# A change to a kernel

A Trainium2 kernel in raw Bass. Each change is traced through the code before it is run; then its result is given, and at the end why.

## The inputs

The reference program's inputs, by name, type and shape:

~~~text
x: float32 [3125, 128]
src: int32 [53125]
dst: int32 [53125]
edge_type_16: int32 [53125]
edge_type_32: int32 [53125]
L0_gnn_self_weight: float32 [128, 128]
L0_gnn_bases: float32 [2, 128, 128]
L0_gnn_base_weights: float32 [16, 2]
L1_gnn_basis: float32 [2, 4, 128, 128]
L1_gnn_comp: float32 [2, 32, 4]
L1_gnn_loop_w: float32 [2, 128, 128]
L1_gnn_bias: float32 [2, 128]
L2_gnn_W: float32 [128, 128]
L2_gnn_b: float32 [128]
L3_gnn_Wq: float32 [128, 128]
L3_gnn_bq: float32 [128]
L3_gnn_Wk: float32 [128, 128]
L3_gnn_bk: float32 [128]
L3_gnn_Wv: float32 [128, 128]
L3_gnn_bv: float32 [128]
~~~

## The kernel

This version passes the check below. Parts that the changes do not touch are left out, as marked.

~~~python
import math
from collections import namedtuple
from contextlib import ExitStack
import concourse.bass as bass
from concourse import mybir
F32 = mybir.dt.float32
BF16 = mybir.dt.bfloat16
F16 = mybir.dt.float16
I32 = mybir.dt.int32
ALU = mybir.AluOpType
ACT = mybir.ActivationFunctionType
AX_X = mybir.AxisListType.X
P = 128
N = 3125
E = 53125
D = 128
NT = 25
NP = NT * P
EC = 416
EP = EC * P
R16, R32 = 16, 32
NCO = 10
HEADS, HD = 8, 16
GR = 2
NG = EC // GR
W = 24
BMAX = NP + 8
AGW = BMAX + W
GRING = 40
GP = GRING // GR
SRING = 4
PB = 3
CSTEP = 8
NSTEP = EC // CSTEP
LEAD = 12
LOADS = 32
HALF = NG // 2
RING = 512
SLAB = RING + W
HI_CUT = (0, 13, NT)
KEYS = NT * W
OHS = 4
PAIRS = (NT + 1) // 2
ZLAG = 12
DB = 512
DBLK = math.ceil(NP / DB)
AB = 3
QS = 3
QG = 4
QGROUPS = math.ceil(NT / QG)
DUOS = math.ceil(NT / 2)
KB = 26
CB = EC // KB
QC = 4
NQ = EC // QC
WA = 40
QR = 3
NSW = 164
KRING = 64
KQ = KRING // QC
QRING = 8
OH1 = 5
VRING = 3
OR = 3
AGA = BMAX + WA
T_ROW = KB * (P + 1)
T_FUT = T_ROW + KB * 2 * (CB + 1)
T_TAB = T_FUT + HEADS * (KB + 1)
T_W = T_TAB + NSW * 4
def ready(t, size):
    share = min(1.0, P * (t + 1) / N)
    return min(EP // size, math.ceil((share * E + 5 * math.sqrt(E * share * (1 - share))) / size) + 1)
READY = [ready(t, GR * P) for t in range(NT)]
TILE_AT = {r: t for t, r in enumerate(READY)}
READY4 = [ready(t, QC * P) for t in range(NT)]
POST_AT = [math.ceil(r / 4) + 1 for r in READY4]
PAIR_READY = [READY[min(2 * p + 1, NT - 1)] for p in range(PAIRS)]
def room(b):
    done = sum((r + ZLAG // 2 <= b) or (b >= HALF and r <= HALF) for r in PAIR_READY[:PAIRS - 2])
    return P * 2 * (2 + done) - W
DENSE = sorted((READY[t] + 17 + j, t, j) for t in range(NT) for j in range(DBLK))
DENSE_AT = {}
DENSE_NO = {}
# ... lines 84 to 86 left out
PAD_DST = 4095
LOW = -1.0e30
EPS = 1e-5
C_ID = 0
C_I = C_ID + P
C_REL = C_I + NSW
C_EPS = C_REL + 1
C_ONE = C_EPS + 1
C_SL = C_ONE + P
C_SF = C_SL + P
C_LIM = C_SF + P
C_LIM4 = C_LIM + NG
C_ROOM = C_LIM4 + NQ
C_W = C_ROOM + NG
# ... lines 101 to 120 left out
def pickers():
    import numpy as np
    c = np.zeros((NSTEP, NSTEP // 4, P), np.float32)
    for j in range(NSTEP // 4):
        c[4 * j, j, 0:R16] = 1
        c[4 * j + 1, j, 64:64 + R16] = 1
        c[4 * j + 2, j, R16:R16 + R32] = 1
        c[4 * j + 3, j, 64 + R16:64 + R16 + R32] = 1
    return c.reshape(NSTEP, -1)
def bc(ap, axis, n):
    ap = ap.unsqueeze(axis)
    return ap.broadcast_to([*ap.shape[:axis], n, *ap.shape[axis + 1:]])
Engines = namedtuple("Engines", "sync gpsimd tensor scalar vector")
def program(nc, a, out):
    ctx = ExitStack()
    def sb(name, shape, dt=F32):
        return ctx.enter_context(nc.sbuf_tensor(name, shape, dt))
    def dram(name, shape, dt=F32):
        return nc.dram_tensor(name, shape, dt).ap()
    with ctx:
# ... lines 141 to 151 left out
        XH = sb("XH", [P, 2 * NT, D])
        XA = XH[:, 0:NT]
# ... lines 154 to 156 left out
        s_arr = [ctx.enter_context(nc.semaphore(f"s_arr{k}")) for k in range(GP)]
# ... lines 158 to 162 left out
            def _(sp):
                sums.sync(sp)
                att.sync(sp)
            @block.gpsimd
            def _(pool):
                sums.gpsimd(pool)
                att.gpsimd(pool)
            @block.tensor
            def _(pe):
                sums.tensor(pe)
                att.tensor(pe)
            @block.scalar
            def _(act):
                sums.scalar(act, wiped)
                att.scalar(act)
            @block.vector
            def _(dve):
                att.vector(dve, sums.vector(dve))
class Layer:
    def __init__(self, n, table, places, kind, nb, f0, weights, self_term, bias, x_in, x_out, end):
        self.n, self.table, self.places, self.kind, self.nb, self.f0 = n, table, places, kind, nb, f0
        self.weights, self.self_term, self.bias = weights, self_term, bias
        self.x_in, self.x_out, self.end = x_in, x_out, end
def tables(shared):
    pen = shared[:, 0:T_ROW].rearrange("p (k e) -> p k e", k=KB)
    pen_r = shared[0:1, T_ROW:T_FUT].rearrange("p (k b c) -> p k b c", k=KB, b=2)
    pen_f = shared[0:1, T_FUT:T_TAB].rearrange("p (h k) -> p h k", h=HEADS)
    tab = shared[:, T_TAB:T_W].rearrange("p (s f) -> p s f", f=4)
    return pen, pen_r, pen_f, tab
def sum_layers(nc, ctx, a, d, con, dst_s, base4, n_f, ns_i, XH, idx, shared, cont, s_arr):
    def sb(name, shape, dt=F32):
        return ctx.enter_context(nc.sbuf_tensor(name, shape, dt))
    def psum(name, shape):
        return ctx.enter_context(nc.psum_tensor(name, shape, F32))
    def sem(name):
        return ctx.enter_context(nc.semaphore(name))
# ... lines 199 to 202 left out
    G = sb("G", [P, GRING, D])
# ... lines 204 to 226 left out
    S = sb("S", [P, SRING * GR, 4 * W])
# ... lines 228 to 247 left out
    XA, H = XH[:, 0:NT], XH[:, NT:2 * NT]
# ... lines 249 to 289 left out
    X_C = P
# ... lines 291 to 315 left out
    N_NP, N_LATE, N_SPAN, N_FULL, N_RUNS, N_BAD, N_F, N_NF, N_IT, N_NEG = range(10)
# ... lines 317 to 319 left out
    END = NG + 20
    L = [
# ... lines 322 to 327 left out
    def tile_at(i):
        return TILE_AT.get(i)
    def step_at(i):
        return i // 4 if i % 4 == 0 and 0 <= i // 4 < NSTEP else None
    def pairs_of(l):
        if l.n == 2:
            return []
        return [p for p in range(PAIRS) if (PAIR_READY[p] <= HALF) == (l.n == 0)]
    def pair_slot(l, p):
        return 2 * (PAIR_READY[p] - HALF * l.n) + 4
    def pair_adds(l, p):
        return 2 * (PAIR_READY[p] - HALF * l.n)
    def pair_place(p):
        first = 2 * P * p
        width = min(2 * P, NP - first)
        return slice(first % RING, first % RING + width), slice(first, first + width)
    def pass_end(eng, turn):
        eng.reg_add(turn, turn, 1)
        eng.sem_inc(s_end, 1)
        eng.wait_ge(s_go, eng.snap(turn, min_val=1, max_val=1000))
        eng.nop(nofuse=True)
    def passes(eng, count, turn, body):
        with eng.Fori(0, count):
            body()
            pass_end(eng, turn)
    def loops(eng):
        eng.wait_ge(s_np, 7)
        return eng.value_load(np_i[0:1, 0:1], min_val=1, max_val=200)
    def iterations(eng):
        eng.wait_ge(s_fl, 9)
        return eng.value_load(np_i[0:1, 1:2], min_val=1, max_val=400)
# ... lines 359 to 374 left out
        def store_rows(l, t, region):
            sp.wait_ge(s_done, t + 1)
            sp.dma_start(region[t * P:(t + 1) * P, :], l.x_out[:, t, :]).then_inc(s_st, 16)
        def store_pair(l, p):
            here, there = pair_place(p)
            sp.wait_ge(s_bad, pair_adds(l, p))
            if (n := sum(q % 2 == 1 and q < p for q in pairs_of(l))) > 0:
                sp.wait_ge(s_fold, n)
            sp.dma_start(d["A"][:, :, there].rearrange("s p n -> p s n"), slab[:, :, here]).then_inc(s_ast[p % 2], 16)
        def load_counts(t):
            if t >= AB:
                sp.wait_ge(s_dm, DENSE_NO[t - AB, DBLK - 1] + 1)
            sp.dma_start(A_s[:, t % AB, :], d["A"][t]).then_inc(s_A[t % AB], 16)
        def rows_of(region):
            return region.rearrange("(t p) d -> p t d", p=P)
# ... lines 390 to 424 left out
        def post_body():
            for u in range(DUOS):
                n = min(2, NT - 2 * u)
                rows = d["kv"][2 * u * P:(2 * u + n) * P, :].rearrange("(t p) e -> p t e", p=P)
                sp.wait_ge(s_kv, u + 1)
                sp.dma_start(rows, kv_s[:, u % 3, 0:n, :]).then_inc(s_kvst[u % 3], 16)
            for t in range(NT):
                sp.wait_ge(s_q[5], t // QG + 1)
                sp.dma_start(d["q"][t * P:(t + 1) * P, :], q_p[:, t].rearrange("p s d -> p (s d)")).then_inc(s_qst, 16)
            sp.wait_ge(s_qst, 16 * NT)
# ... lines 435 to 442 left out
    def gpsimd(pool):
# ... lines 444 to 448 left out
        def body(l):
            if l.n == 2:
                pool.wait_ge(s_it, 4)
            for c in range(EC):
                g = c // GR
                if g >= GP and c % (4 * GR) == 0:
                    pool.wait_ge(s_mm, g - GP + 4)
                pool.indirect_dma_start(G[:, c % GRING, :], None, l.table,
                                        bass.IndirectOffsetOnAxis(ap=l.places[:, c:c + 1], axis=0)
                                        ).then_inc(s_arr[g % GP], 16)
        def post_body():
            pool.dma_start(ends[:, 0], a["clast"].partition_broadcast(1)).then_inc(s_rows, 16)
            pool.dma_start(ends[:, 1], a["cfirst"].partition_broadcast(1)).then_inc(s_rows, 16)
            pool.dma_start(bends, a["bends"].partition_broadcast(P)).then_inc(s_rows, 16)
            for c in range(CB):
                pool.dma_start(dT_flat[c * HEADS:(c + 1) * HEADS], a["runs"][c].partition_broadcast(HEADS)).then_inc(s_dT, 16)
            pool.wait_ge(s_rows, 48)
            pool.wait_ge(s_dT, 16 * CB)
        def first_body():
            body(L[0])
            pool.wait_ge(s_np, 7)
            pool.load([count], np_i[0:1, 0:1])
# ... lines 471 to 474 left out
        for k in range(3):
            pool.wait_ge(s_kvst[k], 16 * len(range(k, DUOS, 3)))
        pool.wait_ge(s_pen, KB // 2)
        pool.wait_ge(s_row, 7)
        pool.sem_inc(s_end, 1)
# ... lines 480 to 486 left out
        def coef_pick(s):
            if s > 0:
                pe.wait_ge(s_eq, s)
            pe.matmul(p_a[:], pick_b[:, s // 4 * P:(s // 4 + 1) * P], typ_b[:, s % 4, :], start=True,
                      stop=True).then_inc(s_pick, 1)
        def coef_sum(s, turned):
            pe.wait_ge(s_eq, s + 1)
            if s > 0:
                pe.wait_ge(s_cf, s)
            if turned > 0:
                pe.wait_ge(s_xtc, turned)
            for j in range(4):
                for k in range(3):
                    last = pe.matmul(p_xt[:, X_C + j * 2 * NCO:X_C + (j + 1) * 2 * NCO],
                                     oht[:, s % 2, j * P:(j + 1) * P], wsplit[:, k, :], start=(k == 0), stop=(k == 2))
            last.then_inc(s_cmm, 1)
        def sums(l, g, landed):
            width = l.nb * W
            pe.wait_ge(s_S, g + 1)
            if g >= PB:
                pe.wait_ge(s_added, g - PB + 1)
            pe.wait_ge(s_arr[g % GP], landed[g % GP >= NG % GP] + 16 * GR * (g // GP + 1))
            for k in range(GR):
                c = g * GR + k
                last = pe.matmul(p_g[:, g % PB, 0:width], G[:, c % GRING, :], S[:, c % (SRING * GR), 0:width],
                                 start=(k == 0), stop=(k == GR - 1))
            last.then_inc(s_mm, 1)
        def counts(b, half):
            lo, hi = HI_CUT[half], HI_CUT[half + 1]
            pe.wait_ge(s_hot, 2 * (b + 1))
            if b > 0:
                pe.wait_ge(s_bad, 2 * (b - 1) + half + 1)
            for k in range(GR):
                slot = (b * GR + k) % OHS
                last = pe.matmul(p_d[:, 1 + half, 0:(hi - lo) * W], lows[:, slot, :], keys[:, slot, lo * W:hi * W],
                                 start=(k == 0), stop=(k == GR - 1))
            last.then_inc(s_bmm, 1)
        def transposed(l, t, coefs):
            if t > 0:
                pe.wait_ge(s_xtc, t)
            if coefs > 0:
                pe.wait_ge(s_cf, coefs)
            if l.n == 0 and t == 0:
                pe.wait_ge(s_xin, 16)
            pe.transpose(p_xt[:, 0:D], l.x_in[:, t, :], ident).then_inc(s_xtr, 1)
        def product(l, t):
            pe.wait_ge(s_added, READY[t])
            pe.wait_ge(s_xtc, t + 1)
            if t > 0:
                pe.wait_ge({"res": s_y, "tanh": s_done, "tanh_res": s_tanh}[l.kind], t)
            rows = slice(t * P, (t + 1) * P)
            for b in range(l.nb):
                pe.matmul(p_o[:, 0:D], agg[:, b, rows], l.weights[b], start=(b == 0), stop=False)
            last = pe.matmul(p_o[:, 0:D], xt_s[:, t % 2, :], l.self_term, start=False, stop=(l.bias is None))
            if l.bias is not None:
                last = pe.matmul(p_o[:, 0:D], ones_row, l.bias, start=False, stop=True)
            last.then_inc(s_o, 1)
        def dense(n, t, j):
            cols = slice(j * DB, min((j + 1) * DB, NP))
            width = cols.stop - cols.start
            if j == 0:
                pe.wait_ge(s_q[4], t + 1)
                pe.wait_ge(s_A[t % AB], 16 * (t // AB + 1))
            if n >= 3:
                pe.wait_ge(s_da, n - 2)
            for k in range(QR):
                last = pe.matmul(p_d[:, n % 3, 0:width], q_s[:, t % QS, k, :], A_s[:, t % AB, cols], start=(k == 0),
                                 stop=(k == QR - 1))
            last.then_inc(s_dm, 1)
# ... lines 556 to 580 left out
        def last_product(u):
            if u >= 3:
                pe.wait_ge(s_y0, u - 2)
            for j in range(min(2, NT - 2 * u)):
                t = 2 * u + j
                last = pe.matmul(p_g[:, u % 3, j * D:(j + 1) * D], aggT[:, t * P:(t + 1) * P], w_lin[:], start=True,
                                 stop=True)
            last.then_inc(s_o, 1)
        def last_transposed(u):
            pe.wait_ge(s_done, u + 1)
            if u >= 2:
                pe.wait_ge(s_xtc, u - 1)
            for j in range(min(2, NT - 2 * u)):
                last = pe.transpose((p_xt, p_o)[u % 2][:, j * D:(j + 1) * D], XA[:, 2 * u + j, :], ident)
            last.then_inc(s_xtr, 1)
        def keys_values(u):
            pe.wait_ge(s_xtc, u + 1)
            if u >= 3:
                pe.wait_ge(s_kv, u - 2)
            for j in range(min(2, NT - 2 * u)):
                last = pe.matmul(p_d[:, u % 3, j * 2 * D:(j + 1) * 2 * D], H[:, 2 * u + j, :], w_qkv[:, D:3 * D],
                                 start=True, stop=True)
            last.then_inc(s_pkv, 1)
        def queries(g):
            if g < 3:
                pe.wait_ge(s_kv, DUOS - 2 + g)
            else:
                pe.wait_ge(s_q[0], g - 2)
            for j in range(min(QG, NT - g * QG)):
                last = pe.matmul(p_d[:, (DUOS + g) % 3, j * D:(j + 1) * D], H[:, g * QG + j, :], w_qkv[:, 0:D],
                                 start=True, stop=True)
            last.then_inc(s_pq, 1)
        def post_body():
            last_product(0)
            for u in range(DUOS + 1):
                if u + 1 < DUOS:
                    last_product(u + 1)
                if u >= 1:
                    keys_values(u - 1)
                if u < DUOS:
                    last_transposed(u)
            for g in range(QGROUPS):
                queries(g)
# ... lines 624 to 628 left out
    def scalar(act, wiped):
# ... lines 630 to 638 left out
        def coef_out(s):
            act.wait_ge(s_cmm, s + 1)
            act.activation(coef[:, s * CSTEP:(s + 1) * CSTEP, :].rearrange("p c f -> p (c f)"),
                           p_xt[:, X_C:X_C + CSTEP * NCO], ACT.Copy).then_inc(s_cf, 1)
        def copy_transposed(t, used):
            act.wait_ge(s_xtr, t + 1)
            if t >= 2:
                act.wait_ge(used, t - 1)
            act.activation(xt_s[:, t % 2, :], p_xt[:, 0:D], ACT.Copy).then_inc(s_xtc, 1)
        def tanh(l, t):
            act.wait_ge(s_o, t + 1)
            if l.kind == "tanh":
                act.activation(l.x_out[:, t, :], p_o[:, 0:D], ACT.Tanh).then_inc(s_done, 1)
            else:
                if t >= 2:
                    act.wait_ge(s_y, t - 1)
                act.activation(act_o[:, t % 2, :], p_o[:, 0:D], ACT.Tanh)
                act.activation(act_r[:, t % 2, :], p_o[:, 0:D], ACT.Relu, scale=Z).then_inc(s_tanh, 1)
        def deviation(t):
            act.wait_ge(s_ba, t + 1)
            if t >= 2:
                act.wait_ge(s_rs, t - 1)
            act.activation(std[:, t % 2, :], mv[:, t % 2, 1:2], ACT.Sqrt, bias=con[:, C_EPS:C_EPS + 1],
                           scale=1.0).then_inc(s_std, 1)
        def deviations(u):
            n = min(2, NT - 2 * u)
            two = slice(u % 2 * 2, u % 2 * 2 + n)
            act.wait_ge(s_ba, u + 1)
            if u >= 2:
                act.wait_ge(s_rs, u - 1)
            act.activation(std[:, two, 0], mv[:, two, 1], ACT.Sqrt, bias=con[:, C_EPS:C_EPS + 1], scale=1.0).then_inc(s_std, 1)
        def last_copy(u):
            n = min(2, NT - 2 * u)
            act.wait_ge(s_xtr, u + 1)
            act.activation(H[:, 2 * u:2 * u + n, :].rearrange("p t d -> p (t d)"), (p_xt, p_o)[u % 2][:, 0:n * D],
                           ACT.Copy).then_inc(s_xtc, 1)
        def wipe(k):
            for ap in wiped:
                n = ap.shape[1]
                act.activation(ap[:, k * n // DUOS:(k + 1) * n // DUOS],
                               bc(con[:, C_ONE:C_ONE + 1], 2, (k + 1) * n // DUOS - k * n // DUOS)[:, 0], ACT.Copy,
                               scale=0.0).then_inc(s_wipe, 1)
        def chunk_tables(n):
            two = pen[:, 2 * n:2 * n + 2]
            act.wait_ge(s_tab, n + 1)
            act.activation(two, two, ACT.Copy, scale=-LOW, bias=LOW).then_inc(s_pen, 1)
        def part(g, k):
            tiles = slice(g * QG, min((g + 1) * QG, NT))
            act.wait_ge(s_q[2 * k], g + 1)
            act.activation(q_p[:, tiles, k, :], q_f[:, g % 3, 0:tiles.stop - tiles.start, :],
                           ACT.Copy).then_inc(s_q[2 * k + 1], 1)
# ... lines 690 to 703 left out
        def post_body():
            for u in range(DUOS):
# ... lines 706 to 708 left out
                for n in (2 * u - 14, 2 * u - 13):
                    if u >= 7:
                        chunk_tables(n)
            for n in range(2 * DUOS - 14, KB // 2):
                chunk_tables(n)
            for i in range(QGROUPS + 2):
# ... lines 715 to 718 left out
        act.wait_ge(s_ball, 16)
        act.activation(b_q, b_q, ACT.Copy, scale=float(HD) ** -0.5).then_inc(s_bq, 1)
        act.activation(agg[:].rearrange("p b n -> p (b n)"), bc(con[:, C_ONE:C_ONE + 1], 2, 4 * AGW)[:, 0], ACT.Copy,
                       scale=0.0).then_inc(s_clr, 1)
        passes(act, npass, turn, lambda: sums_body(L[1]))
# ... lines 724 to 726 left out
    def vector(dve):
# ... lines 728 to 730 left out
        dve.tensor_tensor(rel_0[:].rearrange("p (g k) -> p g k", k=GR), dst_s[:].rearrange("p (g k) -> p g k", k=GR),
                          bc(base_b[:], 2, GR), ALU.subtract).then_inc(s_prep, 1)
        dve.tensor_tensor(span_r[:, 0], last_b, base_b[:], ALU.subtract).then_inc(s_prep, 1)
        dve.wait_ge(s_prep, 2)
# ... lines 735 to 823 left out
        def coef_eq(s):
            dve.wait_ge(s_pick, s + 1)
            if s >= 2:
                dve.wait_ge(s_cmm, s - 1)
            dve.tensor_scalar(oht[:, s % 2, :], p_a[:], con[:, C_REL:C_REL + 1], None,
                              ALU.is_equal).then_inc(s_eq, 1)
        def factors(l, g):
# ... lines 831 to 836 left out
            for k in range(GR):
                c = c0 + k
                last = dve.scalar_tensor_tensor(S[:, slot + k, 0:l.nb * W].rearrange("p (b w) -> p b w", w=W),
                                                bc(iota, 1, l.nb), rel[:, c:c + 1],
                                                bc(coef[:, c, l.f0:l.f0 + l.nb], 2, W), ALU.is_equal, ALU.mult)
            last.then_inc(s_S, 1)
        def add(l, g):
            if g % LOADS == 0:
                n = min(LOADS, NG - g)
                dve.load(base_regs[0:n], base_w[0:1, g:g + n])
            off = dve.snap(base_regs[g % LOADS], min_val=0, max_val=BMAX)
# ... lines 848 to 857 left out
        def one_hots(l, i):
            b, c, slot = i // 2, l.n * HALF * GR + i, i % OHS
            if b >= 2:
                dve.wait_ge(s_bmm, 2 * (b - 1))
            dve.tensor_scalar(keys[:, slot, :], iota_h[:], key_f[:, c:c + 1], None, ALU.is_equal)
            dve.tensor_scalar(lows[:, slot, :], iota_h[:, 0:P], lo_f[:, c:c + 1], None, ALU.is_equal).then_inc(s_hot, 1)
        def count_add(l, b, half):
            n = LOADS // 2
            if half == 0 and b % n == 0:
                at = l.n * HALF + b
                m = min(n, HALF - b)
                dve.load(ring_regs[0:m], ring_w[0:1, at:at + m])
            off = dve.snap(ring_regs[b % n], min_val=0, max_val=RING - 1)
# ... lines 871 to 892 left out
        def residual(l, t):
            if t == 0:
                dve.wait_ge(s_xin, 16 if l.n == 0 else 16 * NT)
            if l.kind == "tanh_res":
                dve.wait_ge(s_tanh, t + 1)
                dve.scalar_tensor_tensor(y[:, t % 2, :], act_o[:, t % 2, :], M1, XA[:, t, :], ALU.mult,
                                         ALU.add).then_inc(s_y0, 1)
                dve.wait_ge(s_y0, t + 1)
                dve.tensor_tensor(y[:, t % 2, :], y[:, t % 2, :], act_r[:, t % 2, :], ALU.add).then_inc(s_y, 1)
            else:
                dve.wait_ge(s_o, t + 1)
                dve.tensor_tensor(y[:, t % 2, :], p_o[:, 0:D], XA[:, t, :], ALU.add).then_inc(s_y, 1)
        def statistics(t):
            dve.wait_ge(s_y, t + 1)
            dve.bn_stats(bn6[:, t % 2, :], y[:, t % 2, :]).then_inc(s_bs, 1)
        def moments(t):
            dve.wait_ge(s_bs, t + 1)
            if t >= 2:
                dve.wait_ge(s_done, t - 1)
            dve.bn_aggr(mv[:, t % 2, :], bn6[:, t % 2, :]).then_inc(s_ba, 1)
        def inverse(t):
            dve.wait_ge(s_std, t + 1)
            dve.reciprocal(rstd[:, t % 2, :], std[:, t % 2, :]).then_inc(s_rs, 1)
        def normalise(t):
            dve.wait_ge(s_rs, t + 1)
            dve.tensor_scalar(XA[:, t, :], y[:, t % 2, :], mv[:, t % 2, 0:1], rstd[:, t % 2, :], ALU.subtract,
                              ALU.mult).then_inc(s_done, 1)
        def split(t, step, values, n, after):
# ... lines 921 to 930 left out
            elif step == 3:
                ins = dve.tensor_tensor(r[:, 1], r[:, 0], row[:, 1, :], ALU.subtract)
            else:
                ins = dve.tensor_copy(row[:, 2, :], r[:, 1])
            ins.then_inc(s_q[step], 1)
        def dense_add(n, t, j):
            cols = slice(j * DB, min((j + 1) * DB, NP))
            width = cols.stop - cols.start
            dve.wait_ge(s_dm, n + 1)
            if t == 0:
                dve.tensor_copy(aggT[:, cols], p_d[:, n % 3, 0:width]).then_inc(s_da, 1)
                return
            dve.wait_ge(s_da, DENSE_NO[t - 1, j] + 1)
            dve.tensor_tensor(aggT[:, cols], aggT[:, cols], p_d[:, n % 3, 0:width], ALU.add).then_inc(s_da, 1)
        def iteration_start():
# ... lines 946 to 959 left out
            dve.tensor_scalar(rel[:], rel_0[:], SHIFT, None, ALU.subtract).then_inc(s_it, 1)
            dve.tensor_scalar(base_w[:], base_b[0:1, :], SHIFT[0:1], float(BMAX), ALU.add, ALU.min).then_inc(s_it, 1)
            four = coef[:, :, 6:10]
            dve.tensor_scalar(four, four, M1, None, ALU.mult).then_inc(s_it, 1)
# ... lines 964 to 972 left out
        def sums_body(l):
            for i in range(-LEAD, l.end):
# ... lines 975 to 1005 left out
                if l.n < 2 and i == NG + 2:
                    dve.tensor_scalar(rel[:], rel[:], -float(W), None, ALU.add).then_inc(s_it, 1)
                    dve.tensor_scalar(base_w[:], base_w[:], float(W), float(BMAX), ALU.add,
                                      ALU.min).then_inc(s_it, 1)
        def row_tables(n):
            if n == 0:
# ... lines 1012 to 1024 left out
            elif n == 5:
                ins = dve.tensor_scalar(pen_r[:, :, 1, 0:CB], eq_r[:, 1].rearrange("p (k c) -> p k c", c=CB), -1.0,
                                        -LOW, ALU.add, ALU.mult)
            else:
                ins = dve.tensor_scalar(pen_f[:, :, 0:KB], bc(eq_f, 1, HEADS), -1.0, -LOW, ALU.add, ALU.mult)
            ins.then_inc(s_row, 1)
        def chunk_tables(n):
            two = slice(2 * n, 2 * n + 2)
            if n == 0:
                dve.wait_ge(s_dT, 16 * CB)
            dve.tensor_tensor(pen[:, two], dT[:, two, 0:P + 1], dT[:, two, 1:P + 2], ALU.is_equal).then_inc(s_tab, 1)
        def last_front(u):
            n = min(2, NT - 2 * u)
            two = slice(u % 2 * 2, u % 2 * 2 + n)
            tiles = slice(2 * u, 2 * u + n)
            dve.wait_ge(s_o, u + 1)
            if u >= 2:
                dve.wait_ge(s_done, u - 1)
            dve.tensor_tensor(y[:, two, :], p_g[:, u % 3, 0:n * D].rearrange("p (t d) -> p t d", d=D), bc(b_lin, 1, n),
                              ALU.add).then_inc(s_y0, 1)
            dve.wait_ge(s_y0, u + 1)
# ... lines 1046 to 1054 left out
        def last_back(u, aside):
            n = min(2, NT - 2 * u)
            two = slice(u % 2 * 2, u % 2 * 2 + n)
            dve.wait_ge(s_std, u + 1)
            dve.reciprocal(rstd[:, two, :], std[:, two, :]).then_inc(s_rs, 1)
            dve.wait_ge(s_rs, u + 1)
            for j in range(n):
                t, k = 2 * u + j, two.start + j
                last = dve.tensor_scalar(XH[:, t:t + NT + 1, :][:, bass.ds(aside, 1), :].rearrange("p a d -> p (a d)"),
                                         y[:, k, :], mv[:, k, 0:1], rstd[:, k, :], ALU.subtract, ALU.mult)
            last.then_inc(s_done, 1)
        def keys_values(u):
            n = min(2, NT - 2 * u)
            dve.wait_ge(s_pkv, u + 1)
            if u >= 3:
                dve.wait_ge(s_kvst[u % 3], 16 * (u // 3))
            dve.tensor_tensor(kv_s[:, u % 3, 0:n, :], p_d[:, u % 3, 0:n * 2 * D].rearrange("p (t d) -> p t d", t=n),
                              bc(b_kv, 1, n), ALU.add).then_inc(s_kv, 1)
        def scaled(g):
            n = min(QG, NT - g * QG)
            dve.wait_ge(s_pq, g + 1)
            if g >= 3:
                dve.wait_ge(s_q[5], g - 2)
            dve.scalar_tensor_tensor(q_f[:, g % 3, 0:n, :], p_d[:, (DUOS + g) % 3, 0:n * D].rearrange("p (t d) -> p t d", d=D),
                                     float(HD) ** -0.5, bc(b_q, 1, n), ALU.mult, ALU.add).then_inc(s_q[0], 1)
        def rest(g, k):
            n = min(QG, NT - g * QG)
            dve.wait_ge(s_q[2 * k - 1], g + 1)
            part = q_f[:, g % 3, 0:n, :]
            dve.tensor_tensor(part, part, q_p[:, g * QG:g * QG + n, k - 1, :], ALU.subtract).then_inc(s_q[2 * k], 1)
# ... lines 1085 to 1107 left out
        def pass_close():
            dve.reg_add(turn, turn, 1)
            dve.wait_ge(s_end, dve.snap(turn, min_val=1, max_val=1000) * 4)
            dve.nop(nofuse=True)
            dve.sem_clear(per_pass)
            dve.sem_inc(s_go, 1)
# ... lines 1114 to 1133 left out
def attention(nc, ctx, out, d, con, dst_s, base4, ns_i, XH, idx, shared, cont, s_arr):
    def sb(name, shape, dt=F32):
        return ctx.enter_context(nc.sbuf_tensor(name, shape, dt))
    def psum(name, shape):
        return ctx.enter_context(nc.psum_tensor(name, shape, F32))
    def sem(name):
        return ctx.enter_context(nc.semaphore(name))
# ... lines 1141 to 1144 left out
    G = sb("G2", [P, KRING, 2 * D])
    agg = sb("agg2", [P, 2, AGA])
    SC = sb("SC", [P, EC, HEADS])
# ... lines 1148 to 1155 left out
    QW = sb("QW", [QR * WA, QRING, D], BF16)
    x3, prod = XH[:, 0:NT], XH[:, NT:NT + CB]
    hs = sb("hs", [P, CB, HEADS])
    FB = sb("FB", [P, 2, P])
    R0 = sb("R0", [1, 2, HEADS, CB + 1])
    R1 = sb("R1", [1, 2, HEADS, CB + 1])
    R2 = sb("R2", [1, 2, P])
    pen_b = sb("pen_b", [1, 2, 2, HEADS, CB + 1])
    RB = sb("RB", [1, HEADS, KB + 1])
    fut = sb("fut", [1, 2, HEADS, KB + 1])
    ic = sb("ic", [P, 2])
    M = sb("M", [P, 2, P])
    Dt = sb("Dt", [P, P])
    pT = sb("pT", [P, P])
    ps = sb("ps", [P, 2, CB, HEADS])
    al = sb("al", [P, 2])
    PV = sb("PV", [P, VRING, QC, D])
    zt = sb("zt", [P, 2, HEADS])
    zr = sb("zr", [P, 2, HEADS])
    ot = XH[:, NT + CB:NT + CB + 2]
    y = XH[:, NT + CB + 2:NT + CB + 4]
    bn6 = sb("bn62", [P, 2, 6])
    mv = sb("mv2", [P, 2, 2])
    std = sb("std2", [P, 2, 1])
    rstd = sb("rstd2", [P, 2, 1])
    o_s = XH[:, NT + CB + 4:NT + CB + 4 + OR]
    p_oh = psum("p_oh", [P, QC * P])
    p_qe = psum("p_qe", [P, 2, QC * D])
    p_sT = psum("p_sT", [P, 512])
    p_sm = psum("p_sm", [P, 512])
    p_bk = psum("p_bk", [P, 512])
    p_w = psum("p_w", [P, 2, 512])
    X_COL, X_DIF, X_OUT = 256, 258, 128
    s_lay, s_keep = sem("s_lay2"), sem("s_keep")
    s_oh1, s_ohn, s_oh, s_ohc, s_qe, s_prod, s_tree, s_sc, s_sT = (
        sem(f"a_{k}") for k in ("oh1", "ohn", "oh", "ohc", "qe", "prod", "tree", "sc", "sT"))
    s_fb, s_rows, s_r0, s_pen, s_scan, s_carry, s_r2, s_cols, s_ic, s_fb2, s_m, s_d = (
        sem(f"a_{k}") for k in ("fb", "rows", "r0", "pen", "scan", "carry", "r2", "cols", "ic", "fb2", "m", "d"))
    s_ex, s_bk, s_ps, s_df, s_a1, s_al, s_rsc, s_pv, s_mm, s_add = (
        sem(f"a_{k}") for k in ("ex", "bk", "ps", "df", "a1", "al", "rsc", "pv", "mm", "add"))
    s_z1, s_z2, s_ot, s_po, s_y, s_bs, s_ba, s_std, s_rs, s_done = (
        sem(f"a_{k}") for k in ("z1", "z2", "ot", "po", "y", "bs", "ba", "std", "rs", "done"))
    s_qw = [sem(f"s_qw{k}") for k in range(QRING)]
    s_os = [sem(f"s_os{k}") for k in range(OR)]
    per_sweep = range(s_lay.num, s_os[OR - 1].num + 1)
    s_pp = sem("s_pp")
    s_end, s_go = sem("s_end2"), sem("s_go2")
    def p_po(t):
        return p_bk if t < NT - 1 else p_sT
    def in_step(k):
        return [t for t in range(NT) if POST_AT[t] == k]
    def posted_before(k):
        return sum(POST_AT[t] < k for t in range(NT))
    def batch(k):
        return 0 <= k < KB
    STEPS = range(-1, KB + 3)
    DVE_STEPS = range(-2, KB + 3)
    def passes(eng, ns, turn, body):
        with eng.Fori(0, ns):
            body()
            eng.reg_add(turn, turn, 1)
            eng.sem_inc(s_end, 1)
            eng.wait_ge(s_go, eng.snap(turn, min_val=1, max_val=1000))
            eng.nop(nofuse=True)
    def flat(ap):
        return ap.rearrange("p h c -> p (h c)")
    def sync(sp):
        turn = sp.alloc_register("turn2_sp")
        sp.reg_mov(turn, 0)
        ns = sp.value_load(ns_i[0:1, 0:1], min_val=1, max_val=NSW)
        regs = [sp.alloc_register(f"qoff{k}") for k in range(QRING)]
        def window(q):
            if q % QRING == 0:
                sp.load(regs, q_off[0:1, q:q + QRING])
            off = sp.snap(regs[q % QRING], min_val=0, max_val=NP)
            if q >= QRING:
                sp.wait_ge(s_qe, q - QRING + 1)
            sp.dma_start(QW[:, q % QRING, :], d["q"][bass.ds(off, WA), :].rearrange("n (s d) -> (n s) d", s=QR)).then_inc(s_qw[q % QRING], 16)
        def store(t):
            rows = min(N - t * P, P)
            sp.wait_ge(s_done, t + 1)
            sp.dma_start(out[t * P:t * P + rows, :], o_s[0:rows, t % OR, :]).then_inc(s_os[t % OR], 16)
        def body():
            sp.wait_ge(s_lay, 2)
            for k in range(-2, KB + 3):
                if batch(k + 2):
                    for j in range(4):
                        window((k + 2) * 4 + j)
                for t in in_step(k - 1):
                    store(t)
            for k in range(OR):
                sp.wait_ge(s_os[k], 16 * len(range(k, NT, OR)))
        passes(sp, ns, turn, body)
    def gpsimd(pool):
        turn = pool.alloc_register("turn2_pool")
        pool.reg_mov(turn, 0)
        ns = pool.value_load(ns_i[0:1, 0:1], min_val=1, max_val=NSW)
        def body():
            for c in range(EC):
                if c >= KRING and c % (2 * QC) == 0:
                    pool.wait_ge(s_pv, (c - KRING) // QC + 2)
                pool.indirect_dma_start(G[:, c % KRING, :], None, d["kv"],
                                        bass.IndirectOffsetOnAxis(ap=idx[:, c:c + 1], axis=0)
                                        ).then_inc(s_arr[c // QC % KQ], 16)
        passes(pool, ns, turn, body)
    def tensor(pe):
        turn = pe.alloc_register("turn2_pe")
        pe.reg_mov(turn, 0)
        ns = pe.value_load(ns_i[0:1, 0:1], min_val=1, max_val=NSW)
        pe.wait_ge(s_pp, 1)
        for j in range(2):
            pe.matmul(p_w[:, j, :], SC[0:1, 0:CB, :].rearrange("p c h -> p (c h)"),
                      SC[0:1, 0:4 * CB, :].rearrange("p c h -> p (c h)"), start=True, stop=True)
        def one_hot_rows(q):
            k, j = q // 4, q % 4
            pe.wait_ge(s_ohn, q + 1)
            if q > 0:
                pe.wait_ge(s_ohc, q)
            for c in range(QC):
                last = pe.matmul(p_oh[0:QR * WA, c * P:(c + 1) * P], ohn[:, k % 2, j * QC + c, :], idb[:],
                                 start=True, stop=True)
            last.then_inc(s_oh, 1)
        def queries(q):
            pe.wait_ge(s_ohc, q + 1)
            pe.wait_ge(s_qw[q % QRING], 16 * (q // QRING + 1))
            if q >= 2:
                pe.wait_ge(s_prod, q - 1)
            for c in range(QC):
                last = pe.matmul(p_qe[:, q % 2, c * D:(c + 1) * D], oht[:, q % QRING, c * P:(c + 1) * P],
                                 QW[:, q % QRING, :], start=True, stop=True)
            last.then_inc(s_qe, 1)
        def rows(k):
            pe.wait_ge(s_fb, k + 1)
            pe.matmul(p_sm[0:1, 0:P], FB[:, 0, P - 1:P], ident, start=True, stop=True)
            pe.matmul(p_sm[0:1, P:2 * P], FB[:, 1, 0:1], ident, start=True, stop=True).then_inc(s_rows, 1)
        def columns(k):
            pe.wait_ge(s_r2, k + 1)
            pe.matmul(p_sm[:, X_COL:X_COL + 1], R2[0:1, 0, :], one, start=True, stop=True)
            pe.matmul(p_sm[:, X_COL + 1:X_COL + 2], R2[0:1, 1, :], one, start=True,
                      stop=True).then_inc(s_cols, 1)
        def difference(k):
            pe.wait_ge(s_m, k + 1)
            pe.matmul(p_sm[:, X_DIF:X_DIF + 1], con[:, C_SL:C_SL + P], M[:, (k - 1) % 2, P - 1:P], start=True,
                      stop=False)
            pe.matmul(p_sm[:, X_DIF:X_DIF + 1], con[:, C_SF:C_SF + P], M[:, k % 2, 0:1], start=False,
                      stop=True).then_inc(s_df, 1)
        def weights_back(k):
            pe.wait_ge(s_ex, k + 1)
            if k > 0:
                pe.wait_ge(s_ps, k)
            if (n := posted_before(k + 1)) > 0:
                pe.wait_ge(s_ot, n)
            pe.transpose(p_bk[:, 0:P], pT[:], ident).then_inc(s_bk, 1)
        def window_sums(q):
            k, j = q // 4, q % 4
            pe.wait_ge(s_pv, q + 1)
            pe.wait_ge(s_oh1, q + 1)
            if q >= 2:
                pe.wait_ge(s_add, q - 1)
            for c in range(QC):
                pe.matmul(p_w[:, q % 2, 0:WA], PV[:, q % VRING, c, :], oh1[:, k % OH1, j * QC + c, :], start=(c == 0),
                          stop=(c == QC - 1))
            for c in range(QC):
                last = pe.matmul(p_w[0:HEADS, q % 2, WA:2 * WA], ps[:, k % 2, j * QC + c, :],
                                 oh1[:, k % OH1, j * QC + c, :], start=(c == 0), stop=(c == QC - 1))
            last.then_inc(s_mm, 1)
        def scores_t(k):
            pe.wait_ge(s_sc, k + 1)
            pe.transpose(p_sT[:, 0:P], SC[:, k * CB:(k + 1) * CB, :].rearrange("p c h -> p (c h)"),
                         ident).then_inc(s_sT, 1)
        def output_t(t):
            nodes = slice(t * P, (t + 1) * P)
            pe.wait_ge(s_add, 4 * (POST_AT[t] - 1))
            if t < NT - 1:
                pe.wait_ge(s_ps, min(POST_AT[t], KB))
                if t > 0:
                    pe.wait_ge(s_ot, t)
            else:
                pe.wait_ge(s_d, KB)
            pe.transpose(p_po(t)[:, X_OUT:X_OUT + P], agg[:, 0, nodes], ident)
            pe.matmul(p_po(t)[:, X_OUT + P:X_OUT + P + HEADS], agg[0:HEADS, 1, nodes], con[0:HEADS, C_ID:C_ID + HEADS],
                      start=True, stop=True).then_inc(s_po, 1)
        def body():
            for k in STEPS:
                now, mid, old, nxt = batch(k), batch(k - 1), batch(k - 2), batch(k + 1)
                if old:
                    window_sums(4 * k - 8)
                if mid:
                    scores_t(k - 1)
                if now:
                    queries(4 * k)
                if old:
                    window_sums(4 * k - 7)
                if now:
                    queries(4 * k + 1)
                if mid:
                    rows(k - 1)
                if old:
                    window_sums(4 * k - 6)
                if now:
                    queries(4 * k + 2)
                if mid:
                    columns(k - 1)
                if nxt:
                    one_hot_rows(4 * k + 4)
# ... lines 1361 to 1376 left out
    def scalar(act):
# ... lines 1378 to 1382 left out
        def thrice(q):
            k, j = q // 4, q % 4
            act.wait_ge(s_oh1, q + 1)
            if k >= 2:
                act.wait_ge(s_oh, 4 * (k - 1))
            chunks = slice(j * QC, (j + 1) * QC)
            act.activation(ohn[:, k % 2, chunks].rearrange("p c (w s) -> p c w s", s=QR),
                           bc(oh1[:, k % OH1, chunks], 3, QR), ACT.Copy).then_inc(s_ohn, 1)
        def one_hot_copy(q):
            act.wait_ge(s_oh, q + 1)
            if q >= QRING:
                act.wait_ge(s_qe, q - QRING + 1)
            act.activation(oht[:, q % QRING, :], p_oh[0:QR * WA, :], ACT.Copy).then_inc(s_ohc, 1)
        def rows_copy(k):
            act.wait_ge(s_rows, k + 1)
            act.activation(R0[0:1, 0, :, 1:CB + 1], p_sm[0:1, 0:P].rearrange("p (c h) -> p h c", h=HEADS), ACT.Copy)
            act.activation(R0[0:1, 1, :, 0:CB], p_sm[0:1, P:2 * P].rearrange("p (c h) -> p h c", h=HEADS),
                           ACT.Copy).then_inc(s_r0, 1)
        def penalties(k):
            if k >= 2:
                act.wait_ge(s_scan, k - 1)
            act.activation(pen_b[0:1, k % 2], bc(pen_r[0:1, k], 2, HEADS), ACT.Copy).then_inc(s_pen, 1)
        def rows_ordered(k):
            act.wait_ge(s_scan, k + 1)
            act.activation(R2[0:1, 0].rearrange("p (c h) -> p h c", h=HEADS), R1[0:1, 0, :, 0:CB], ACT.Copy)
            act.activation(R2[0:1, 1].rearrange("p (c h) -> p h c", h=HEADS), R1[0:1, 1, :, 1:CB + 1],
                           ACT.Copy).then_inc(s_r2, 1)
        def columns_copy(k):
            act.wait_ge(s_cols, k + 1)
            act.activation(ic[:], p_sm[:, X_COL:X_COL + 2], ACT.Copy).then_inc(s_ic, 1)
        def weights(k):
            act.wait_ge(s_d, k + 1)
            act.activation(pT[:], Dt[:], ACT.Exp).then_inc(s_ex, 1)
        def weights_copy(k):
            act.wait_ge(s_bk, k + 1)
            if k >= 2:
                act.wait_ge(s_mm, 4 * (k - 1))
            act.activation(ps[:, k % 2].rearrange("p c h -> p (c h)"), p_bk[:, 0:P], ACT.Copy).then_inc(s_ps, 1)
        def fade(k):
            act.wait_ge(s_a1, k)
            act.activation(al[:, 1:2], al[:, 0:1], ACT.Exp).then_inc(s_al, 1)
        def deviation(t):
            act.wait_ge(s_ba, t + 1)
            if t >= 2:
                act.wait_ge(s_rs, t - 1)
            act.activation(std[:, t % 2, :], mv[:, t % 2, 1:2], ACT.Sqrt, bias=con[:, C_EPS:C_EPS + 1],
                           scale=1.0).then_inc(s_std, 1)
# ... lines 1430 to 1460 left out
    def vector(dve, turn_sums):
# ... lines 1462 to 1469 left out
        def sweep_start():
            at = dve.snap(turn, min_val=0, max_val=NSW - 1)
            dve.tensor_copy(cur[:], tab[:, bass.ds(at, 1), :].rearrange("p a b -> p (a b)")).then_inc(s_lay, 1)
            dve.wait_ge(s_lay, 1)
            dve.tensor_scalar(q_off[:], base4[0:1, :], cur[0:1, 1:2], float(NP), ALU.add, ALU.min).then_inc(s_lay, 1)
            dve.tensor_scalar(base_w[:], base4[0:1, :], cur[0:1, 0:1], float(BMAX), ALU.add,
                              ALU.min).then_inc(s_lay, 1)
            dve.scalar_tensor_tensor(rel[:].rearrange("p (q c) -> p q c", c=QC),
                                     dst_s[:].rearrange("p (q c) -> p q c", c=QC), cur[:, 0:1],
                                     bc(base4[:], 2, QC), ALU.subtract, ALU.subtract).then_inc(s_lay, 1)
            dve.tensor_tensor_scan(flat(fut[0:1, 0])[:, ::-1], flat(pen_f)[:, ::-1], flat(RB[:])[:, ::-1], LOW,
                                   ALU.add, ALU.max).then_inc(s_lay, 1)
# ... lines 1482 to 1487 left out
        def one_hots(k):
            if k >= OH1:
                dve.wait_ge(s_mm, 4 * (k - OH1 + 1))
                dve.wait_ge(s_ohn, 4 * (k - OH1 + 1))
            for j in range(4):
                c = k * CB + j * QC
                dve.tensor_tensor(oh1[:, k % OH1, j * QC:(j + 1) * QC, :], bc(iota, 1, QC),
                                  bc(rel[:, c:c + QC], 2, WA), ALU.is_equal).then_inc(s_oh1, 1)
        def products(q, landed):
            j, slot = q % 4, q * QC % KRING
            dve.wait_ge(s_qe, q + 1)
            dve.wait_ge(s_arr[q % KQ], landed[q % KQ >= NQ % KQ] + 16 * QC * (q // KQ + 1))
            dve.tensor_tensor(prod[:, j * QC:(j + 1) * QC, :], p_qe[:, q % 2].rearrange("p (c d) -> p c d", d=D),
                              G[:, slot:slot + QC, 0:D], ALU.mult).then_inc(s_prod, 1)
        def head_part(q):
            j = q % 4
            dve.wait_ge(s_prod, q + 1)
            dve.tensor_reduce(hs[:, j * QC:(j + 1) * QC, :],
                              prod[:, j * QC:(j + 1) * QC, :].rearrange("p c (d h) -> p c h d", h=HEADS), AX_X,
                              ALU.add).then_inc(s_tree, 1)
        def head_sums(k):
            dve.wait_ge(s_tree, 4 * k + 4)
            here = SC[:, k * CB:(k + 1) * CB, :]
            dve.tensor_tensor(here, here, hs[:], ALU.add).then_inc(s_sc, 1)
        def scans(k, start, end):
            s = p_sT[:, 0:P]
            dve.tensor_tensor_scan(FB[:, 0, :], pen[:, k, 0:P], s, start, ALU.add, ALU.max)
            return dve.tensor_tensor_scan(FB[:, 1, ::-1], pen[:, k, 1:P + 1][:, ::-1], s[:, ::-1], end, ALU.add,
                                          ALU.max)
        def chunk_max(k):
            dve.wait_ge(s_sT, k + 1)
            scans(k, LOW, LOW).then_inc(s_fb, 1)
        def row_max(k):
            dve.wait_ge(s_r0, k + 1)
            if k > 0:
                dve.wait_ge(s_carry, k)
            dve.wait_ge(s_pen, k + 1)
            edge = pen_b[0:1, k % 2]
            dve.tensor_tensor_scan(flat(R1[0:1, 0]), flat(edge[:, 0]), flat(R0[0:1, 0]), LOW, ALU.add, ALU.max)
            dve.tensor_tensor_scan(flat(R1[0:1, 1])[:, ::-1], flat(edge[:, 1])[:, ::-1], flat(R0[0:1, 1])[:, ::-1],
                                   LOW, ALU.add, ALU.max).then_inc(s_scan, 1)
            dve.wait_ge(s_scan, k + 1)
            last = dve.tensor_copy(RB[0:1, :, k], R1[0:1, 1, :, 0])
            if k + 1 < KB:
                dve.tensor_copy(R0[0:1, 0, :, 0], R1[0:1, 0, :, CB])
                last = dve.tensor_copy(R0[0:1, 1, :, CB], fut[0:1, 1, :, k + 2])
            last.then_inc(s_carry, 1)
        def segment_max(k):
            dve.wait_ge(s_ic, k + 1)
            scans(k, ic[:, 0:1], ic[:, 1:2]).then_inc(s_fb2, 1)
            dve.wait_ge(s_fb2, k + 1)
            dve.tensor_tensor(M[:, k % 2, :], FB[:, 0, :], FB[:, 1, :], ALU.max).then_inc(s_m, 1)
            dve.wait_ge(s_m, k + 1)
            dve.tensor_tensor(Dt[:], p_sT[:, 0:P], M[:, k % 2, :], ALU.subtract).then_inc(s_d, 1)
        def fade_log(k):
            dve.wait_ge(s_df, k)
            dve.tensor_scalar(al[:, 0:1], p_sm[:, X_DIF:X_DIF + 1], 0.0, cont[:, k:k + 1], ALU.min,
                              ALU.mult).then_inc(s_a1, 1)
        def values(q):
            k, j, slot = q // 4, q % 4, q * QC % KRING
            dve.wait_ge(s_ps, k + 1)
            if q >= VRING:
                dve.wait_ge(s_mm, q - VRING + 1)
            dve.tensor_tensor(PV[:, q % VRING].rearrange("p c (d h) -> p c d h", h=HEADS),
                              G[:, slot:slot + QC, D:2 * D].rearrange("p c (d h) -> p c d h", h=HEADS),
                              bc(ps[:, k % 2, j * QC:(j + 1) * QC, :], 2, HD), ALU.mult).then_inc(s_pv, 1)
        def rescale(k):
            if (k - 1) % QRING == 0:
                n = min(QRING, KB - k)
                dve.load(first_reg[0:n], base4[0:1, 4 * k:4 * (k + n):4])
            off = dve.snap(first_reg[(k - 1) % QRING], min_val=0, max_val=BMAX)
            dve.wait_ge(s_al, k)
            dve.wait_ge(s_add, 4 * k)
            place = agg[:, 0:2, bass.ds(off, 1)]
            dve.tensor_scalar(place, place, al[:, 1:2], None, ALU.mult).then_inc(s_rsc, 1)
        def add(q):
            k, j = q // 4, q % 4
            if q % QRING == 0:
                dve.load(add_regs, base_w[0:1, q:q + QRING])
            off = dve.snap(add_regs[q % QRING], min_val=0, max_val=BMAX)
            if k > 0 and j == 0:
                dve.wait_ge(s_rsc, k)
            if q > 0:
                dve.wait_ge(s_add, q)
            else:
                dve.wait_ge(s_keep, 1)
            dve.wait_ge(s_mm, q + 1)
            place = agg[:, 0:2, bass.ds(off, WA)]
            dve.tensor_tensor(place, place, p_w[:, q % 2, 0:2 * WA].rearrange("p (b w) -> p b w", w=WA),
                              ALU.add).then_inc(s_add, 1)
        def outputs(t):
            heads = lambda ap: ap.rearrange("p (d h) -> p d h", h=HEADS)
            dve.wait_ge(s_po, t + 1)
            dve.tensor_scalar(zt[:, t % 2, :], p_po(t)[:, X_OUT + P:X_OUT + P + HEADS], 1e-30, None, ALU.max).then_inc(s_z1, 1)
            dve.wait_ge(s_z1, t + 1)
            dve.reciprocal(zr[:, t % 2, :], zt[:, t % 2, :]).then_inc(s_z2, 1)
            dve.wait_ge(s_z2, t + 1)
            dve.tensor_tensor(heads(ot[:, t % 2, :]), heads(p_po(t)[:, X_OUT:X_OUT + P]), bc(zr[:, t % 2, :], 1, HD),
                              ALU.mult).then_inc(s_ot, 1)
            dve.wait_ge(s_ot, t + 1)
            dve.tensor_tensor(y[:, t % 2, :], ot[:, t % 2, :], x3[:, t, :], ALU.add).then_inc(s_y, 1)
            dve.wait_ge(s_y, t + 1)
# ... lines 1590 to 1592 left out
        def normalise(t):
            dve.wait_ge(s_std, t + 1)
            dve.reciprocal(rstd[:, t % 2, :], std[:, t % 2, :]).then_inc(s_rs, 1)
            dve.wait_ge(s_rs, t + 1)
            if t >= OR:
                dve.wait_ge(s_os[t % OR], 16 * (t // OR))
            dve.tensor_scalar(o_s[:, t % OR, :], y[:, t % 2, :], mv[:, t % 2, 0:1], rstd[:, t % 2, :], ALU.subtract,
                              ALU.mult).then_inc(s_done, 1)
        before = dve.snap(turn_sums, min_val=1, max_val=1000)
# ... lines 1602 to 1658 left out
def layout(i):
# ... lines 1660 to 1673 left out
    return {
# ... lines 1675 to 1680 left out
        "last4": f(ends[1::2, -1]),
        "runs": f(flat[np.arange(EC)[:, None] * P + np.arange(P + 2)].reshape(KB, CB, P + 2).transpose(1, 0, 2)
                  ).reshape(CB, KB * (P + 2)),
        "clast": f(flat[0::P]),
        "cfirst": f(flat[1::P]),
# ... lines 1686 to 1700 left out
def kernel(**inputs):
# ... lines 1702 to 1707 left out
    aps = {k[3:]: nc.dram_tensor(k, v.shape, _mybir.dt.from_np(v.dtype), kind="ExternalInput").ap()
           for k, v in arrays.items()}
    out = nc.dram_tensor("out_x", (N, D), _mybir.dt.float32, kind="ExternalOutput").ap()
# ... lines 1711 to 1714 left out
~~~

## The check

Each version is built for the chip and then run in the instruction-level simulator with its race detector on. The run must end, and the outputs must be finite and agree with the reference within bounds. A version can fail by a data race, a semaphore race, a deadlock, NaN or inf, wrong values, a read of memory that it has not written, or a refusal by the build. The simulator fills memory that was never written with NaN and refuses most reads of bytes that still belong to an earlier tile.

## Change 1, to the kernel above

~~~diff
--- before.py
+++ after.py
@@ -1185,7 +1185,7 @@
     p_sm = psum("p_sm", [P, 512])
     p_bk = psum("p_bk", [P, 512])
     p_w = psum("p_w", [P, 2, 512])
-    X_COL, X_DIF, X_OUT = 256, 258, 128
+    X_COL, X_DIF, X_OUT = 256, 258, 264
     s_lay, s_keep = sem("s_lay2"), sem("s_keep")
     s_oh1, s_ohn, s_oh, s_ohc, s_qe, s_prod, s_tree, s_sc, s_sT = (
         sem(f"a_{k}") for k in ("oh1", "ohn", "oh", "ohc", "qe", "prod", "tree", "sc", "sT"))
@@ -1201,7 +1201,7 @@
     s_pp = sem("s_pp")
     s_end, s_go = sem("s_end2"), sem("s_go2")
     def p_po(t):
-        return p_bk if t < NT - 1 else p_sT
+        return p_sm if t < NT - 1 else p_sT
     def in_step(k):
         return [t for t in range(NT) if POST_AT[t] == k]
     def posted_before(k):
@@ -1286,6 +1286,8 @@
             last.then_inc(s_qe, 1)
         def rows(k):
             pe.wait_ge(s_fb, k + 1)
+            if (n := posted_before(k + 1)) > 0:
+                pe.wait_ge(s_ot, n)
             pe.matmul(p_sm[0:1, 0:P], FB[:, 0, P - 1:P], ident, start=True, stop=True)
             pe.matmul(p_sm[0:1, P:2 * P], FB[:, 1, 0:1], ident, start=True, stop=True).then_inc(s_rows, 1)
         def columns(k):
@@ -1303,8 +1305,7 @@
             pe.wait_ge(s_ex, k + 1)
             if k > 0:
                 pe.wait_ge(s_ps, k)
-            if (n := posted_before(k + 1)) > 0:
-                pe.wait_ge(s_ot, n)
+                pe.wait_ge(s_pv, 4 * k)
             pe.transpose(p_bk[:, 0:P], pT[:], ident).then_inc(s_bk, 1)
         def window_sums(q):
             k, j = q // 4, q % 4
@@ -1327,7 +1328,7 @@
             nodes = slice(t * P, (t + 1) * P)
             pe.wait_ge(s_add, 4 * (POST_AT[t] - 1))
             if t < NT - 1:
-                pe.wait_ge(s_ps, min(POST_AT[t], KB))
+                pe.wait_ge(s_a1, min(POST_AT[t], KB) - 1)
                 if t > 0:
                     pe.wait_ge(s_ot, t)
             else:
@@ -1545,12 +1546,12 @@
                               ALU.mult).then_inc(s_a1, 1)
         def values(q):
             k, j, slot = q // 4, q % 4, q * QC % KRING
-            dve.wait_ge(s_ps, k + 1)
+            dve.wait_ge(s_bk, k + 1)
             if q >= VRING:
                 dve.wait_ge(s_mm, q - VRING + 1)
             dve.tensor_tensor(PV[:, q % VRING].rearrange("p c (d h) -> p c d h", h=HEADS),
                               G[:, slot:slot + QC, D:2 * D].rearrange("p c (d h) -> p c d h", h=HEADS),
-                              bc(ps[:, k % 2, j * QC:(j + 1) * QC, :], 2, HD), ALU.mult).then_inc(s_pv, 1)
+                              bc(p_bk[:, j * QC * HEADS:(j + 1) * QC * HEADS].rearrange("p (c h) -> p c h", h=HEADS), 2, HD), ALU.mult).then_inc(s_pv, 1)
         def rescale(k):
             if (k - 1) % QRING == 0:
                 n = min(QRING, KB - k)
~~~

### Trace

1. Hunks in order.
 - `X_OUT` goes from 128 to 264.
 - `p_po` places tiles 0..23 in `p_sm` instead of `p_bk`; tile 24 stays in `p_sT`.
 - `rows` gains the `s_ot` wait.
 - `weights_back` loses it and gains `pe.wait_ge(s_pv, 4 * k)` for k>0.
 - `output_t` waits on `s_a1` instead of `s_ps`.
 - `values` waits on `s_bk` and reads `p_bk` instead of `ps`.

2. Columns. Output uses 264..391 and 392..399 of 512 fp32, inside one 2 KiB bank. In `p_sm`, rows use 0..255, the columns 256 and 257, the difference 258. No bytes overlap.

3. Does a flag clear hurt? The two matmuls of `difference` are adjacent on one in-order queue, so no output group opens between them. The output data are single start-and-stop writes. This closes.

4. `s_a1` counts. `fade_log(k)` waits `s_df >= k`, so it serves k=1..25 and `s_a1` reaches 25. `output_t` asks `min(POST_AT, 26) - 1`, at most 25. For POST_AT=10 it asks 9: `fade_log(9)` has read column 258, and `difference(9)` followed `s_m`, hence `s_ic`, the ScalarE column copy. The p_sm readers of batch 9 are finished. The place of `output_t` relative to `difference` lies in left-out tensor lines.

5. Reuse of `p_sm`. `rows(10)` waits `s_ot >= posted_before(11)`, all tiles with POST_AT up to 10. `s_ot` follows the last PSUM read of a tile in `outputs`. So no PE row write meets those reads. Could it hang? DVE must issue those `outputs` before `row_max(10)`, which needs `s_r0`. That DVE order is left out, so this stays open without a finding.

6. Legality of `values`. One tensor input is PSUM, the other, `G`, is SBUF; VectorE may take one PSUM input. The slice `j*32:(j+1)*32` becomes [P,4,8], broadcast to [P,4,16,8], equal to the output shape. Columns 0..127 are written by the transpose before `s_bk`. Legal and written.

7. Overwriting `p_bk`. `weights_back(1)` waits `s_ps >= 1` and `s_pv >= 4`: both readers of batch 0 are done. At k=25 it needs `s_pv >= 100`, `values(99)`. `values(99)` needs `s_mm >= 97`, `window_sums(96)`, issued at the head of step 26, before `weights_back(25)` if that sits in step 26. No cycle appears in the printed lines.

8. Who else reads `p_bk` meanwhile? `weights_copy(k)` on ScalarE waits `s_bk >= k+1` and reads `p_bk[:, 0:P]`. `values(4k)` on VectorE now waits the same `s_bk >= k+1` and reads columns 0..31 on all 128 partitions. Is there an edge between them? Neither waits for the other: `s_ps` is no longer in `values`, and `weights_copy` waits only on `s_bk` and `s_mm >= 4(k-1)`. The Trainium skill's PSUM page says that ScalarE-read against VectorE-read on one bank and quadrant raises a collision too. At k=0 both are released by the same increment. The printed lines leave this pair unordered.

9. What did the removed `s_ps` wait carry besides? `window_sums(q)` reads `ps[:, k % 2, ...]` as the stationary operand, and waits `s_pv`, `s_oh1` and `s_add` only. Formerly `s_pv` implied `s_ps >= k+1`. Now `values(0)` can finish with only `s_bk >= 1`, so `window_sums(0)` has no named wait on the write of `ps[:, 0]`. Does another PE wait supply it? `weights_back(k+1)` waits `s_ps >= k+1`, but belongs to step k+2, whose first line is `window_sums(4k)`; the printed head of the step puts 4k to 4k+2 ahead of it. The old `s_ps` wait in `output_t` is gone.

10. Could a chain through ScalarE order it? `one_hot_rows(q)` waits `s_ohc >= q`; if a later one-hot copy stands behind `weights_copy(k)` on ScalarE's FIFO and PE waits on it in step k+1, the `ps` read is ordered. That order is in left-out scalar and tensor lines. So step 9 is possible, not certain. Such a chain could cover the two `p_bk` reads of step 8 only if DVE's place of `values` sits behind it.

11. Weighing. Column layout, flags, legality and overwrites close. Two orderings were lost with `s_ps`: ScalarE against VectorE in the `p_bk` bank, and the write of `ps` against `window_sums`. Both point to a data race. A pass would need left-out queue order to close both, or a detector that ignores read against read. The forecast is a data race.

Verdict before the run: it fails with a data race (chance of passing: 35 in 100).

### Result

The version failed with a data race.

~~~text
PsumBankConflict: PSUM bank conflict (core 0): Activation READ(p_bk) and the earlier DVE READ(p_bk) both use PSUM bank 5, partitions 0-31, and nothing orders them: the earlier instruction is DVE instruction #4073 and engine Activation is only synchronized with DVE instructions through #4069.
Prior Instruction I-34865 : DVE TensorTensor wait:S[a_bk]>=1 out=[dt.float32@PV_set+512:[[1536, 128], [1, 512]]] in=[dt.float32@G2_set+1152:[[16384, 128], [256, 4], [1, 128]], dt.float32@p_bk_set+32:[[512, 128], [8, 4], [0, 16], [1, 8]]] op=AluOpType.mult  update:S[a_pv]++1
Current Instruction I-18437 : ACT Activation wait:S[a_bk]>=1 out=[dt.float32@ps_set:[[256, 128], [1, 128]]] in=[dt.float32@p_bk_set:[[512, 128], [1, 128]], 0, 1, 0] func=ActivationFunctionType.Copy  update:S[a_ps]++1
~~~

## Trying a fix

Step 8 found this fault. `Activation READ(p_bk)` is `weights_copy(0)`; DVE instruction #4073, at `p_bk_set+32`, is `values(1)`. Both wait only for `a_bk` >= 1, so ACT knows DVE through #4069. Waiting for `s_ps` in `values` orders the reads, and closes step 9's gap.

~~~diff
--- before.py
+++ after.py
@@ -1547,5 +1547,5 @@
         def values(q):
             k, j, slot = q // 4, q % 4, q * QC % KRING
-            dve.wait_ge(s_bk, k + 1)
+            dve.wait_ge(s_ps, k + 1)
             if q >= VRING:
                 dve.wait_ge(s_mm, q - VRING + 1)
~~~

`s_ps` >= k+1 puts each `values` read after the ScalarE copy, hence after the transpose, and `s_pv` again carries the write of `ps` to `window_sums`. The next copy cannot overlap, since `weights_back` waits for `s_pv`. The direct `p_bk` read and the `p_sm` outputs stay. The wait restores the kernel's own order, so it adds no cycle alone; the moved `s_ot` and `s_a1` waits could still hide a deadlock in left-out queue order. Chance of passing: 77 in 100.

The patched version passed the check.

The pass confirms that `values` placed behind the `ps` copy leaves no conflict in the simulator; the patched version was not run on a chip. The patch cures the fault in one line and keeps the direct `p_bk` read and the outputs in `p_sm`. It takes back one part of the change: `values` again starts only after the ScalarE copy, as in the kernel before. The deadlock that the forecast feared in left-out queue order did not appear. No other place to mend shows.

## Why change 1 failed

The deciding rule is that two engines on one PSUM bank and quadrant must be ordered, reads included. The Trainium skill's PSUM page gives it: its measurements have ScalarE reads colliding with VectorE reads, with an error and mostly wrong data, so on a chip either reader could get wrong data where the two overlap in time. Before the change `values` read `ps` and not `p_bk`, so VectorE stayed out of this bank here, and its `s_ps` wait ordered it behind the copy.

The trace in hindsight. Step 8 decided it: it named this pair of engines, the bank, the shared `s_bk` wait and the read-against-read rule. The message's pair has `values(1)`, the neighbour of the `values(4k)` taken as the example. Step 9's possible second fault, `window_sums` reading `ps` without a named wait on its write, was not reported; the patched version lacks it, because `s_pv` again implies `s_ps`. Steps 4, 5, 7, 9 and 10 rested partly on left-out queue order. In the simulator, the pass settles step 5's hang doubt and the new `p_sm` placement of the outputs. It leaves untested whether some chain would have ordered the `ps` write in the failing version.

To carry over. When a consumer is moved from an SBUF copy to the PSUM bank behind it, check that it is ordered against the engine making that copy, since two reads of one bank and quadrant by different engines collide when they overlap in time. Check also which later readers of the copy relied on the wait that was replaced.
